# A change to a kernel

A Trainium2 kernel in raw Bass. Each change is traced through the code before it is run; then its result is given, and at the end why.

## The inputs

From the reference program:

~~~python
kernel_name = 'mk_flamingo_gated_d1_seqx_r8_4c9a9f'
~~~

The reference program's inputs, by name, type and shape:

~~~text
x: float32 [4, 256, 256]
ctx_2048: float32 [4, 256, 256]
g_xattn: float32 [1]
g_ffn: float32 [1]
L0_ffn_w_gate_up: float32 [1408, 256]
L0_ffn_w_down: float32 [256, 704]
~~~

## The kernel

This version passes the check below. Parts that the changes do not touch are left out, as marked.

~~~python
from contextlib import ExitStack
import concourse.bass as bass
from concourse import mybir
ALU = mybir.AluOpType
ACT = mybir.ActivationFunctionType
AX = mybir.AxisListType
F32 = mybir.dt.float32
BF16 = mybir.dt.bfloat16
P = 128
POST = 6
X_LINKS = 3
START = 1
BANK = 512
RING = 3
UNITS = 6
W_EARLY = 6
W_LATE = [("spread", 0), ("turn", 6), ("spread", 1), ("turn", 7), ("spread", 2), ("turn", 8), ("spread", 3)]
ORDER = [("early", 0), ("early", 4), ("late", 0), ("early", 8), ("early", 12), ("late", 8)]
O_SLOT = [0, 2, 1, 3]
EARLY_UNITS = [(0,), (1,)]
LATE_UNITS = [(0, 1), (2, 3)]
def score_unit(m, late, u):
    return 3 * (m - 1) + 2 + u if late else 3 * m + u
def W_CHUNKS(w1T, w2T):
    chunks = []
    for first in (0, 4, 8):
        ts = range(first, min(first + 4, 11))
        for c in range(2):
            chunks.append(([lambda g, d, t=t, c=c: g[:, t, c * P:(c + 1) * P] for t in ts],
                           w1T[:, c, ts[0] * P:(ts[-1] + 1) * P], ts[-1] + 1))
    for first in (0, 2, 4):
        chunks.append(([lambda g, d, t=t, i=i: d[:, t, i * P:(i + 1) * P] for i in (first, first + 1) for t in range(2)],
                       w2T[:, first:first + 2, :].rearrange("p c n -> p (c n)"), 13))
    return chunks
def SCALE_CHUNKS(sw1_row, sw2_row):
    return [(range(0, 4), sw1_row[:, 0:4 * P]), (range(4, 8), sw1_row[:, 4 * P:8 * P]),
            (range(8, 11), sw1_row[:, 8 * P:11 * P]), (range(11, 13), sw2_row[:, :])]
ROUND = 1.5 * 2.0**23
QMAX = 127.0
QUANT_EPS = 1e-8
LN_EPS = 1e-5
MASKED = -1e30
def flamingo_gated_block(nc, x, ctx, g_xattn, g_ffn, w_gate_up, w_down, out):
    B, S, D = x.shape
    T = B * S // P
    QT = S // P
    HD = 16
    H = D // HD
    I = w_down.shape[1]
    OT = 2 * I // P
    DT = D // P
    IC = -(-I // P)
    SLOTS = P // HD
    SCALE = float(HD) ** -0.5
# ... lines 55 to 57 left out
    out_t = out.rearrange("b (t p) d -> p (b t) d", p=P)
    wgu_t = w_gate_up.rearrange("(t p) d -> p t d", p=P)
    wd_t = w_down.rearrange("(t p) i -> p t i", p=P)
    with ExitStack() as stack:
        def sb(name, shape, dt=F32):
            return stack.enter_context(nc.sbuf_tensor(name, shape, dt))
        def sem(name):
            return stack.enter_context(nc.semaphore(name))
        x_sb = sb("x_sb", [P, T, D])
        ctx_sb = sb("ctx_sb", [P, T, D])
        x1 = sb("x1", [P, T, D])
# ... lines 69 to 73 left out
        sw2_row = sb("sw2_row", [P, D])
# ... lines 75 to 106 left out
        gates = sb("gates", [P, 2])
        tg = sb("tg", [P, 2])
# ... lines 109 to 122 left out
        sh = sb("sh", [P, 2])
        rsh = sb("rsh", [P, 2])
        qh = sb("qh", [P, 2])
        o_sb = sb("o_sb", [P, 2, D])
# ... lines 127 to 131 left out
        gu = k_room[:, 0:4 * I].rearrange("p (e n) -> p e n", e=2)
        th = k_room[:, 4 * I:6 * I].rearrange("p (e n) -> p e n", e=2)
        hv = k_room[:, 6 * I:8 * I].rearrange("p (e n) -> p e n", e=2)
        hw = k_room[:, 8 * I:10 * I].rearrange("p (e n) -> p e n", e=2)
        psum = stack.enter_context(nc.psum_tensor("psum", [P, 8 * BANK], F32))
        def banks(first, n, used=None):
            return psum[:, first * BANK:first * BANK + (used or n * BANK)]
        ps_scores = [banks(0, 2), banks(2, 2)]
# ... lines 140 to 150 left out
        ps_h_turn = banks(6, 2, IC * P)
        ps_y = psum[:, 8 * BANK - D:8 * BANK]
        s = {n: sem(n) for n in """x_in x_in_late ctx_in ctx_in_late gates_in wgu_in wd_in nm_rows nm_rows_late o_out
            pool_own ident_made q_padded mask_made hr_padded tg_made
            stats1 mean1 rstd1_made q_ready q1_made qr_made q2_made q3_made q_turned q_stacked
            k_permuted k1_made kr_made k2_made k3_made k_copied k_turned k_stacked
            score_ready score_free nm_split nm_turned nmT_made nm_late_turned nmT_late_made
            w_max w_scaled w_inv w_round w_turned w_taken w_late_turned w_late_taken
            st_ready st_free probs_ready probs_free v_ready oT_made o_turned o_taken post mean2 cmax_made
            eps2 rstd2_made x_links qx_made xr_made x_scaled xq_made xq_turned xqT_made
            gu_ready gu_scaled tanh_done hv_made hw_made hmax_made h_scales qh_made hr_made h_turned hqT_made
            y_ready y_scaled o_scaled o_made o_free""".split()}
        block = stack.enter_context(nc.Block())
        def tile(ap, n):
            return ap[:, bass.ds(n, 1)].squeeze(1) if not isinstance(n, int) else ap[:, n]
        def heads(ap):
            return ap.rearrange("p (h d) -> p h d", d=HD)
        @block.sync
        def _(sp):
            sp.dma_start(x_sb[:, 0:T // 2, :], x_t[:, 0:T // 2, :]).then_inc(s["x_in"], 16)
            sp.dma_start(x_sb[:, T // 2:T, :], x_t[:, T // 2:T, :]).then_inc(s["x_in_late"], 16)
            sp.dma_start(gates[:, 0:1], g_xattn.unsqueeze(0).to_broadcast([P, 1])).then_inc(s["gates_in"], 16)
            sp.dma_start(gates[:, 1:2], g_ffn.unsqueeze(0).to_broadcast([P, 1])).then_inc(s["gates_in"], 16)
            sp.dma_start(wgu_sb[:, :, :], wgu_t).then_inc(s["wgu_in"], 16)
            sp.dma_start(wd_sb[:, :, 0:I], wd_t).then_inc(s["wd_in"], 16)
            groups = [(nmT, 0, T - QT, "nmT_made", "nm_rows"), (nmT_late, T - QT, T, "nmT_late_made", "nm_rows_late")]
            for src, first, end, made, arrived in groups:
                sp.wait_ge(s[made], 1)
                sp.wait_ge(s["score_ready"], 3 * end)
                for part in range(3):
                    row = 5 * HD + part
                    sp.dma_start(q_stack[row:row + 1, first:end, :, :].rearrange("p t h r -> p (t h) r"),
                                 src[:, part, :]).then_inc(s[arrived], 16)
            with sp.Fori(0, T // 2) as i:
                for e in range(2):
                    n = 2 * i + e
                    sp.wait_ge(s["o_made"], n + 3)
                    sp.dma_start(tile(out_t, n), o_sb[:, e, :]).then_inc(s["o_out"], 16)
                    sp.wait_ge(s["o_out"], 16 * n + 16)
                    sp.sem_inc(s["o_free"], 1)
        @block.gpsimd
        def _(pool):
            own = [0]
            def const(ins):
                ins.then_inc(s["pool_own"], 1)
                own[0] += 1
                pool.wait_ge(s["pool_own"], own[0])
            pool.sem_inc(s["score_free"], 2)
            pool.sem_inc(s["st_free"], 2)
            pool.sem_inc(s["probs_free"], RING)
            pool.sem_inc(s["o_made"], 2)
            pool.sem_inc(s["o_free"], 2)
            for n in ("q_turned", "q3_made", "hr_made", "h_turned", "y_ready", "y_scaled", "oT_made", "o_taken",
                      "o_turned"):
# ... lines 205 to 211 left out
            const(pool.affine_select(out=ident[:, :], in_=ident[:, :], compare_op=ALU.not_equal, fill=1.0, base=0,
                                     pattern=[[1, P]], channel_multiplier=-1))
            pool.tensor_scalar(ident_b[:, :], ident[:, :], 1.0, None, ALU.mult).then_inc(s["ident_made"], 1)
            def k_split(n, e):
                k, rest = k_perm[:, n], k_rest[:, e]
                if n >= 2:
                    pool.wait_ge(s["k_turned"], n - 1)
                pool.tensor_scalar(k_parts[:, e, 0], k, 1.0, None, ALU.mult).then_inc(s["k1_made"], 1)
                pool.wait_ge(s["k1_made"], n + 1)
                pool.tensor_tensor(rest, k, k_parts[:, e, 0], ALU.subtract).then_inc(s["kr_made"], 1)
                pool.wait_ge(s["kr_made"], n + 1)
                pool.tensor_scalar(k_parts[:, e, 1], rest, 1.0, None, ALU.mult).then_inc(s["k2_made"], 1)
                pool.wait_ge(s["k2_made"], n + 1)
                pool.tensor_tensor(k_parts[:, e, 2], rest, k_parts[:, e, 1], ALU.subtract).then_inc(s["k3_made"], 1)
                pool.wait_ge(s["k3_made"], n + 1)
            def v_copy(n):
                pool.tensor_scalar(v_aug[:, n, :, 0:HD], heads(ctx_sb[:, n]), tg[:, 0:1], None,
                                   ALU.mult).then_inc(s["v_ready"], 1)
            def rstd(half):
                ts = slice(half * T // 2, (half + 1) * T // 2)
                pool.wait_ge(s["mean1"], (half + 1) * T // 2)
                const(pool.tensor_scalar(rstd1[:, ts], mv1[:, ts, 1], LN_EPS, None, ALU.add))
                pool.tensor_tensor(rstd1[:, ts], rstd1[:, ts], neg_half[:, ts], ALU.pow).then_inc(s["rstd1_made"], 1)
            rstd(0)
            pool.wait_ge(s["k_permuted"], 1)
            k_split(0, 0)
            rstd(1)
            k_split(1, 1)
            const(pool.memset(causal_all[:, :, :], 0.0))
            const(pool.affine_select(out=causal_all[:, :, :], in_=causal_all[:, :, :], compare_op=ALU.is_ge,
                                     fill=MASKED, base=0, pattern=[[0, 4], [-1, P]], channel_multiplier=1))
            const(pool.memset(causal_late[:, :, 0, :], 0.0))
            pool.tensor_scalar(causal_late[:, :, 1, :], causal_all[:, 0:2, :], 1.0, None,
                               ALU.mult).then_inc(s["mask_made"], 1)
            pool.wait_ge(s["k_permuted"], 2)
            k_split(2, 0)
            const(pool.memset(wd_sb[:, :, I:IC * P], ROUND))
            for n in range(3, T):
                k_split(n, n % 2)
                pool.wait_ge(s["w_inv"], 1)
                for t in range(3 * (n - 3), min(3 * (n - 2), OT + DT)):
                    w = wgu_sb[:, t, :] if t < OT else wd_sb[:, t - OT, 0:I]
                    pool.tensor_scalar(w, w, winv[:, t:t + 1], ROUND, ALU.mult, ALU.add).then_inc(s["w_round"], 1)
            assert 3 * (T - 3) >= OT + DT
            const(pool.memset(v_aug[:, :, :, HD:32], 0.0))
            const(pool.memset(v_aug[:, :, :, HD], 1.0))
            pool.wait_ge(s["tg_made"], 1)
            for n in range(T):
                v_copy(n)
            pool.memset(hr[:, :, I:IC * P], ROUND).then_inc(s["hr_padded"], 1)
            def rstd_x(b):
                two = slice(QT * b, QT * b + QT)
                pool.wait_ge(s["eps2"], b + 1)
                pool.tensor_tensor(rstd2[:, two], rstd2[:, two], neg_half[:, two], ALU.pow).then_inc(s["rstd2_made"], 1)
# ... lines 266 to 280 left out
            def times_up(n, e):
                pool.wait_ge(s["hv_made"], n + 1)
                if n >= 2:
                    pool.wait_ge(s["hr_made"], START + n - 1)
                pool.tensor_tensor(hw[:, e, :], hv[:, e, :], gu[:, e, I:2 * I], ALU.mult).then_inc(s["hw_made"], 1)
            def residual(n, e):
                pool.wait_ge(s["y_scaled"], START + n + 1)
                pool.wait_ge(s["o_free"], n + 1)
                pool.tensor_tensor(o_sb[:, e, :], y_sb[:, e, :], sw2_row[:, :], ALU.mult).then_inc(s["o_scaled"], 1)
                pool.wait_ge(s["o_scaled"], n + 1)
                pool.tensor_tensor(o_sb[:, e, :], o_sb[:, e, :], tile(x1, n), ALU.add).then_inc(s["o_made"], 1)
            pool.wait_ge(s["w_late_taken"], len(W_LATE))
            for n in range(T + 2):
                if n < T:
                    times_up(n, n % 2)
                if n >= 2:
                    residual(n - 2, n % 2)
        @block.scalar
        def _(act):
            halves = [(slice(0, T // 2), "ctx_in"), (slice(T // 2, T), "ctx_in_late")]
            for ts, arrived in halves:
                act.dma_start(ctx_sb[:, ts, :], ctx_t[:, ts, :]).then_inc(s[arrived], 16)
            for ts, arrived in halves:
                act.wait_ge(s[arrived], 16)
                act.copy(k_perm[:, ts, :].rearrange("p t (d h) -> p t d h", h=H),
                         ctx_sb[:, ts, :].rearrange("p t (h d) -> p t d h", d=HD)).then_inc(s["k_permuted"], 1)
            act.wait_ge(s["gates_in"], 32)
            act.activation(tg[:, :], gates[:, :], ACT.Tanh).then_inc(s["tg_made"], 1)
            act.wait_ge(s["q_padded"], 1)
            def q1(n, e):
                act.wait_ge(s["q_ready"], n + 1)
                if not isinstance(n, int) or n >= 2:
                    act.wait_ge(s["q_turned"], START + n - 1)
                act.copy(q_parts[:, e, 0:3], q_ln[:, e].unsqueeze(1).to_broadcast([P, 3, D])).then_inc(s["q1_made"], 1)
            def q2(n, e):
                act.wait_ge(s["qr_made"], n + 1)
                act.copy(q_parts[:, e, 3:5], q_rest[:, e].unsqueeze(1).to_broadcast([P, 2, D])).then_inc(s["q2_made"], 1)
            def stack_q(n):
                act.wait_ge(s["q_turned"], START + n + 1)
                act.copy(tile(q_stack, n), ps_q_turn).then_inc(s["q_stacked"], 1)
            def stack_k(n):
                act.wait_ge(s["k_turned"], n + 1)
                act.copy(tile(k_stack, n), ps_k_turn).then_inc(s["k_stacked"], 1)
            def split_step(n, e):
                known = isinstance(n, int)
                if not known or n < T - 2:
                    q1(n + 2, e)
                if not known or n < T - 1:
                    stack_q(n + 1)
                if not known or n < T - 2:
                    q2(n + 2, e)
                if not known or n < T - 1:
                    stack_k(n + 1)
            q1(0, 0)
            q2(0, 0)
            split_step(-1, 1)
            with act.Fori(0, T // 2 - 2) as i:
                for e in range(2):
                    split_step(2 * i + e, e)
            for n in range(T - 4, T):
                split_step(n, n % 2)
            for c, (_, dst, _) in enumerate(W_CHUNKS(w1T, w2T)[:W_EARLY]):
                act.wait_ge(s["w_turned"], c + 1)
                act.activation(dst, ps_w[c % 2][:, 0:dst.shape[-1]], ACT.Copy, bias=-ROUND).then_inc(s["w_taken"], 1)
                if c == 1:
                    act.wait_ge(s["nm_turned"], 1)
                    act.copy(nmT[:, :, :], ps_nm[0:(T - QT) * H]).then_inc(s["nmT_made"], 1)
            def exponentials(b):
                for u in range(UNITS):
                    n = UNITS * b + u
                    act.wait_ge(s["st_ready"], n + 1)
                    act.wait_ge(s["probs_free"], n + 1)
                    act.activation(probs[:, u % RING, :], ps_scores[u % 2], ACT.Exp, scale=SCALE).then_inc(s["st_free"], 1)
                    if u == 2 and (not isinstance(b, int) or b >= 2):
                        round_x(b - 2)
            def round_x(b):
                act.wait_ge(s["qx_made"], b + 1)
                for t in range(QT):
                    c = tile(cen, QT * b + t)
                    act.activation(c, c, ACT.Copy, scale=qx[:, bass.ds(QT * b + t, 1)], bias=ROUND).then_inc(
                        s["xr_made"], 1)
# ... lines 362 to 371 left out
            def tanh(n, e):
                act.wait_ge(s["gu_scaled"], n + 1)
                if not isinstance(n, int) or n >= 2:
                    act.wait_ge(s["hv_made"], n - 1)
                act.activation(th[:, e, :], gu[:, e, 0:I], ACT.Tanh,
                               scale=sx_half[:, bass.ds(n, 1)]).then_inc(s["tanh_done"], 1)
            def round_h(n, e):
                act.wait_ge(s["qh_made"], n + 1)
                if not isinstance(n, int) or n >= 2:
                    act.wait_ge(s["h_turned"], START + n - 1)
                act.activation(hr[:, e, 0:I], hw[:, e, :], ACT.Copy, scale=qh[:, e:e + 1],
                               bias=ROUND).then_inc(s["hr_made"], 1)
            def take_h(n, e):
                act.wait_ge(s["h_turned"], START + n + 1)
                if not isinstance(n, int) or n >= 2:
                    act.wait_ge(s["y_ready"], START + n - 1)
                act.activation(hqT[:, e, :], ps_h_turn, ACT.Copy, bias=-ROUND).then_inc(s["hqT_made"], 1)
            def scale_y(n, e):
                act.wait_ge(s["y_ready"], START + n + 1)
                act.wait_ge(s["o_made"], n + 1)
                act.activation(y_sb[:, e, :], ps_y, ACT.Copy, scale=sh[:, e:e + 1]).then_inc(s["y_scaled"], 1)
            def ffn_step(n, e):
                known = isinstance(n, int)
                if not known or n < T:
                    tanh(n, e)
                if not known or n >= 2:
                    scale_y(n - 2, e)
                if not known or 1 <= n <= T:
                    round_h(n - 1, 1 - e)
                    take_h(n - 1, 1 - e)
            act.wait_ge(s["hr_padded"], 1)
            ffn_step(0, 0)
            ffn_step(1, 1)
            with act.Fori(1, T // 2) as i:
                for e in range(2):
                    ffn_step(2 * i + e, e)
            ffn_step(T, 0)
            ffn_step(T + 1, 1)
        @block.vector
        def _(dve):
            for half, arrived in enumerate(("x_in", "x_in_late")):
                ts = range(half * T // 2, (half + 1) * T // 2)
                dve.wait_ge(s[arrived], 16)
                for t in ts:
                    dve.bn_stats(bn1[:, t], x_sb[:, t]).then_inc(s["stats1"], 1)
                for t in ts:
                    dve.wait_ge(s["stats1"], t + 1)
                    dve.bn_aggr(mv1[:, t], bn1[:, t]).then_inc(s["mean1"], 1)
            def ln(n, e):
                if not isinstance(n, int) or n >= 2:
                    dve.wait_ge(s["q2_made"], n - 1)
                m = tile(mv1, n)
                dve.tensor_scalar(q_ln[:, e].rearrange("p (d h) -> p d h", h=H),
                                  tile(x_sb, n).rearrange("p (h d) -> p d h", d=HD), m[:, 0:1], rstd1[:, bass.ds(n, 1)],
                                  ALU.subtract, ALU.mult).then_inc(s["q_ready"], 1)
            def q_remainder(n, e):
                dve.wait_ge(s["q1_made"], n + 1)
                if not isinstance(n, int) or n >= 2:
                    dve.wait_ge(s["q3_made"], START + n - 1)
                dve.tensor_tensor(q_rest[:, e], q_ln[:, e], q_parts[:, e, 0],
                                  ALU.subtract).then_inc(s["qr_made"], 1)
            def q3(n, e):
                dve.wait_ge(s["q2_made"], n + 1)
                dve.tensor_tensor(q_parts[:, e, 6], q_rest[:, e], q_parts[:, e, 3],
                                  ALU.subtract).then_inc(s["q3_made"], 1)
            def copy_k(n, e):
                dve.wait_ge(s["k2_made"], n + 1)
                dve.tensor_copy(k_parts[:, e, 3:7:3], k_parts[:, e, 0].unsqueeze(1).to_broadcast([P, 2, D])).then_inc(
                    s["k_copied"], 1)
                dve.tensor_copy(k_parts[:, e, 4], k_parts[:, e, 1]).then_inc(s["k_copied"], 1)
            def row_max(m, late, half):
                for u in LATE_UNITS[half] if late else EARLY_UNITS[half]:
                    g = score_unit(m, late, u)
                    nh = 4 if late else 8
                    dve.wait_ge(s["score_ready"], g + 1)
                    dve.tensor_reduce(tile(neg_max, m)[:, nh * u:nh * u + nh],
                                      ps_scores[u % 2].rearrange("p (h k) -> p h k", h=nh), AX.X, ALU.max,
                                      negate=True).then_inc(s["score_free"], 1)
            def split_step(n, e):
                known = isinstance(n, int)
                if not known or n < T - 2:
                    q_remainder(n + 2, e)
                if not known or n >= 0:
                    row_max(n, e == 1, 0)
                if not known or n < T - 2:
                    q3(n + 2, e)
                if not known or n < T - 3:
                    ln(n + 3, 1 - e)
                if not known or n >= 0:
                    row_max(n, e == 1, 1)
                if not known or n < T - 2:
                    copy_k(n + 2, e)
            dve.wait_ge(s["rstd1_made"], 1)
            ln(0, 0)
            ln(1, 1)
            q_remainder(0, 0)
            q3(0, 0)
            copy_k(0, 0)
            split_step(-1, 1)
            dve.wait_ge(s["wgu_in"], 16)
            dve.tensor_reduce(wmax[:, 0:OT], wgu_sb[:, :, :], AX.X, ALU.max,
                              apply_absolute_value=True).then_inc(s["w_max"], 1)
            dve.wait_ge(s["wd_in"], 16)
            dve.tensor_reduce(wmax[:, OT:OT + DT], wd_sb[:, :, 0:I], AX.X, ALU.max,
                              apply_absolute_value=True).then_inc(s["w_max"], 1)
            dve.wait_ge(s["w_max"], 2)
            dve.tensor_scalar(wscale[:, :], wmax[:, :], 1.0 / QMAX, QUANT_EPS, ALU.mult,
                              ALU.max).then_inc(s["w_scaled"], 1)
            dve.wait_ge(s["w_scaled"], 1)
            dve.reciprocal(winv[:, :], wscale[:, :]).then_inc(s["w_inv"], 1)
            dve.wait_ge(s["rstd1_made"], 2)
            def split_max(first, end):
                ts = slice(first, end)
                done = 4 if first else 0
                dve.wait_ge(s["score_free"], 3 * end + 2)
                dve.tensor_copy(nm_parts[:, 0, ts], neg_max[:, ts, :]).then_inc(s["nm_split"], 1)
                dve.wait_ge(s["nm_split"], done + 1)
                dve.tensor_tensor(nm_rest[:, ts, :], neg_max[:, ts, :], nm_parts[:, 0, ts],
                                  ALU.subtract).then_inc(s["nm_split"], 1)
                dve.wait_ge(s["nm_split"], done + 2)
                dve.tensor_copy(nm_parts[:, 1, ts], nm_rest[:, ts, :]).then_inc(s["nm_split"], 1)
                dve.wait_ge(s["nm_split"], done + 3)
                dve.tensor_tensor(nm_parts[:, 2, ts], nm_rest[:, ts, :], nm_parts[:, 1, ts],
                                  ALU.subtract).then_inc(s["nm_split"], 1)
            with dve.Fori(0, T // 2 - 2) as i:
                for e in range(2):
                    split_step(2 * i + e, e)
            for n in range(T - 4, T):
                split_step(n, n % 2)
                if n == T - QT - 1:
                    split_max(0, T - QT)
            split_max(T - QT, T)
            dve.wait_ge(s["nm_late_turned"], 1)
            dve.tensor_copy(nmT_late[:, :, :], ps_nm_late[0:QT * H]).then_inc(s["nmT_late_made"], 1)
            dve.wait_ge(s["tg_made"], 1)
            for k, (kind, c) in enumerate(W_LATE):
                dve.wait_ge(s["w_late_turned"], k + 1)
                if kind == "turn":
# ... lines 510 to 518 left out
            def scale_x(b):
                two = slice(QT * b, QT * b + QT)
                own = [0]
                def link(ins):
                    ins.then_inc(s["x_links"], 1)
                    own[0] += 1
                    dve.wait_ge(s["x_links"], X_LINKS * b + own[0])
# ... lines 526 to 528 left out
                link(dve.reciprocal(rsx[:, two], sx[:, two]))
                dve.tensor_tensor(qx[:, two], rstd2[:, two], rsx[:, two], ALU.mult).then_inc(s["qx_made"], 1)
                assert own[0] == X_LINKS
            def quantise_x(b):
                two = slice(QT * b, QT * b + QT)
                dve.wait_ge(s["xr_made"], QT * b + QT)
                dve.tensor_scalar(xq[:, two, :], cen[:, two, :], ROUND, None, ALU.subtract).then_inc(s["xq_made"], 1)
            def attention_out(b):
                own = [0]
                def link(ins):
                    ins.then_inc(s["post"], 1)
                    own[0] += 1
                    dve.wait_ge(s["post"], POST * b + own[0])
                dve.wait_ge(s["probs_free"], UNITS * b + UNITS + RING)
                if b > 0:
                    dve.wait_ge(s["o_turned"], START + QT * b)
                dve.tensor_copy(oT[:, :, :], ps_o[b % 2]).then_inc(s["oT_made"], 1)
                if b > 0:
                    scale_x(b - 1)
                if b == B - 1:
                    quantise_x(b - 1)
                dve.wait_ge(s["o_turned"], START + QT * b + QT)
                link(dve.reciprocal(rden[:, :, :], ps_att[b % 2][:, :, :, HD]))
                dve.tensor_tensor(att[:, :, :, :], ps_att[b % 2][:, :, :, 0:HD],
                                  rden[:, :, :].unsqueeze(3).to_broadcast([P, QT, H, HD]),
                                  ALU.mult).then_inc(s["o_taken"], 1)
                dve.wait_ge(s["o_taken"], START + b + 1)
                two = slice(QT * b, QT * b + QT)
                link(dve.tensor_tensor(x1[:, two, :], att[:, :, :, :].rearrange("p t h d -> p t (h d)"),
# ... lines 558 to 560 left out
                for t in range(QT):
                    dve.bn_stats(bn2[:, t], tile(x1, QT * b + t)).then_inc(s["post"], 1)
                own[0] += QT
                dve.wait_ge(s["post"], POST * b + own[0])
                for t in range(QT):
                    dve.bn_aggr(mv2[:, t], bn2[:, t]).then_inc(s["mean2"], 1)
                dve.wait_ge(s["mean2"], QT * b + QT)
                dve.tensor_scalar(rstd2[:, two], mv2[:, :, 1], LN_EPS, None, ALU.add).then_inc(s["eps2"], 1)
                for t in range(QT):
                    dve.tensor_scalar(tile(cen, QT * b + t), tile(x1, QT * b + t),
# ... lines 571 to 580 left out
            quantise_x(B - 1)
            dve.tensor_tensor(sxx[:, :], sx[:, :], sx[:, :], ALU.mult).then_inc(s["x_scaled"], 1)
            dve.tensor_scalar(sx_half[:, :], sx[:, :], 0.5, None, ALU.mult).then_inc(s["x_scaled"], 1)
            dve.wait_ge(s["x_scaled"], 2)
            dve.tensor_scalar(h_unit[:, :], sxx[:, :], 0.5, None, ALU.mult).then_inc(s["x_scaled"], 1)
            dve.tensor_scalar(h_unit_q[:, :], sxx[:, :], 0.5 / QMAX, None, ALU.mult).then_inc(s["x_scaled"], 1)
            dve.wait_ge(s["x_scaled"], 4)
            dve.wait_ge(s["w_late_taken"], len(W_LATE))
            def scale_gu(n, e):
                dve.wait_ge(s["gu_ready"], n + 1)
                if not isinstance(n, int) or n >= 2:
                    dve.wait_ge(s["hw_made"], n - 1)
                dve.tensor_tensor(gu[:, e, :], ps_gu[e], sw1_row[:, :], ALU.mult).then_inc(s["gu_scaled"], 1)
            def silu_part(n, e):
                dve.wait_ge(s["tanh_done"], n + 1)
                dve.scalar_tensor_tensor(out=hv[:, e, :], in0=th[:, e, :], scalar=1.0, in1=gu[:, e, 0:I],
                                         op0=ALU.add, op1=ALU.mult).then_inc(s["hv_made"], 1)
            def max_h(n, e):
                dve.wait_ge(s["hw_made"], n + 1)
                dve.tensor_reduce(hmax[:, e:e + 1], hw[:, e, :], AX.X, ALU.max,
                                  apply_absolute_value=True).then_inc(s["hmax_made"], 1)
            def scale_h(n, e):
                if not isinstance(n, int) or n >= 2:
                    dve.wait_ge(s["y_scaled"], START + n - 1)
                dve.wait_ge(s["hmax_made"], n + 1)
                dve.tensor_scalar(sh[:, e:e + 1], hmax[:, e:e + 1], h_unit_q[:, bass.ds(n, 1)], QUANT_EPS, ALU.mult,
                                  ALU.max).then_inc(s["h_scales"], 1)
            def invert_h(n, e):
                if not isinstance(n, int) or n >= 2:
                    dve.wait_ge(s["hr_made"], START + n - 1)
                dve.wait_ge(s["h_scales"], 2 * n + 1)
                dve.reciprocal(rsh[:, e:e + 1], sh[:, e:e + 1]).then_inc(s["h_scales"], 1)
                dve.wait_ge(s["h_scales"], 2 * n + 2)
                dve.tensor_scalar(qh[:, e:e + 1], rsh[:, e:e + 1], h_unit[:, bass.ds(n, 1)], None,
                                  ALU.mult).then_inc(s["qh_made"], 1)
            def ffn_step(n, e):
                known = isinstance(n, int)
                if not known or n < T:
                    scale_gu(n, e)
                if not known or n >= 1:
                    max_h(n - 1, 1 - e)
                    scale_h(n - 1, 1 - e)
                    invert_h(n - 1, 1 - e)
                if not known or n < T:
                    silu_part(n, e)
            ffn_step(0, 0)
            ffn_step(1, 1)
            with dve.Fori(1, T // 2) as i:
                for e in range(2):
                    ffn_step(2 * i + e, e)
            ffn_step(T, 0)
        @block.tensor
        def _(pe):
            pe.wait_ge(s["ident_made"], 1)
            def turn_k(n, e):
                pe.wait_ge(s["k3_made"], n + 1)
                pe.wait_ge(s["k_copied"], 2 * n + 2)
                if not isinstance(n, int) or n > 0:
                    pe.wait_ge(s["k_stacked"], n)
                for h in range(H):
                    last = pe.transpose(ps_k_turn[:, h, :],
                                        k_parts[:, e, :, :].rearrange("p s (d h) -> p (s d) h", h=H)[:, :, h],
                                        ident_b[:, :])
                last.then_inc(s["k_turned"], 1)
            def turn_q(n, e):
                pe.wait_ge(s["q3_made"], START + n + 1)
                if not isinstance(n, int) or n > 0:
                    pe.wait_ge(s["q_stacked"], n)
                for h in range(H):
                    last = pe.transpose(ps_q_turn[:, h, :],
                                        q_parts[:, e, :, :].rearrange("p s (d h) -> p (s d) h", h=H)[:, :, h],
                                        ident_b[:, :])
                last.then_inc(s["q_turned"], 1)
            def scores(m, late, half):
                for u in LATE_UNITS[half] if late else EARLY_UNITS[half]:
                    pe.wait_ge(s["score_free"], score_unit(m, late, u) + 1)
# ... lines 657 to 670 left out
                    last.then_inc(s["score_ready"], 1)
            def split_step(n, e):
                if not isinstance(n, int) or n < T - 1:
                    turn_q(n + 1, 1 - e)
                else:
                    pe.wait_ge(s["q_stacked"], T)
                pe.wait_ge(s["k_stacked"], n + 1)
                scores(n, e == 1, 0)
                if not isinstance(n, int) or n < T - 1:
                    turn_k(n + 1, 1 - e)
                scores(n, e == 1, 1)
            turn_k(0, 0)
            turn_q(0, 0)
            pe.wait_ge(s["mask_made"], 1)
            with pe.Fori(0, T // 2 - 1) as i:
                for e in range(2):
                    split_step(2 * i + e, e)
            split_step(T - 2, 0)
            chunks = W_CHUNKS(w1T, w2T)
            def turn_w(c, to):
                blocks, _, rounded = chunks[c]
                pe.wait_ge(s["w_round"], rounded)
                for j, blk in enumerate(blocks):
                    last = pe.transpose(to[:, j * P:(j + 1) * P], blk(wgu_sb, wd_sb), ident[:, :])
                return last
            def spread(c, to):
                for j, t in enumerate(SCALE_CHUNKS(sw1_row, sw2_row)[c][0]):
                    last = pe.matmul(to[:, j * P:(j + 1) * P], wscale[:, t:t + 1].to_broadcast([P, P]),
                                     ident[:, :], start=True, stop=True)
                return last
            def late_weights(k):
                if k == 1:
                    pe.wait_ge(s["nmT_late_made"], 1)
                if k >= 2:
                    pe.wait_ge(s["w_late_taken"], k - 1)
                kind, c = W_LATE[k]
                (turn_w if kind == "turn" else spread)(c, ps_late[k % 2]).then_inc(s["w_late_turned"], 1)
            def turn_max(to, first, end):
                for part in range(3):
                    last = pe.transpose(to[0:(end - first) * H, part, :],
                                        nm_parts[:, part, first:end].rearrange("p t h -> p (t h)"), ident_b[:, :])
                return last
# ... lines 713 to 755 left out
            def turn_o(b):
                pe.wait_ge(s["oT_made"], START + b + 1)
                for t in range(QT):
                    for four in range(4):
                        last = pe.transpose(ps_att[b % 2][:, t, 4 * four:4 * four + 4, :].rearrange("p h d -> p (h d)"),
                                            oT[:, O_SLOT[four], t * P:(t + 1) * P], ident[:, :])
                    last.then_inc(s["o_turned"], 1)
# ... lines 763 to 771 left out
            for b in range(B):
                for u in range(UNITS):
# ... lines 774 to 780 left out
                    if u == 0 and b > 1:
                        pe.wait_ge(s["o_taken"], START + b - 1)
                    values(b, u)
                    if b == 0 and 1 + u < len(W_LATE):
# ... lines 785 to 787 left out
            turn_o(B - 1)
            def turn_x(to, ts):
                for i, t in enumerate(ts):
                    for c in range(DT):
                        last = pe.transpose(to[:, i, c, :], xq[:, t, c * P:(c + 1) * P], ident_b[:, :])
                last.then_inc(s["xq_turned"], 1)
            def gate_up(n, e):
                pe.wait_ge(s["gu_scaled"], n - 1) if not isinstance(n, int) or n >= 2 else None
                for at in range(0, 2 * I, BANK):
                    to = min(at + BANK, 2 * I)
                    for c in range(DT):
                        last = pe.matmul(ps_gu[e][:, at:to], tile(xqT, n)[:, c, :], w1T[:, c, at:to],
                                         start=(c == 0), stop=(c == DT - 1))
                last.then_inc(s["gu_ready"], 1)
            def turn_h(n, e):
                pe.wait_ge(s["hr_made"], START + n + 1)
                pe.wait_ge(s["y_scaled"], START + n)
                for c in range(IC):
                    last = pe.transpose(ps_h_turn[:, c * P:(c + 1) * P], hr[:, e, c * P:(c + 1) * P], ident[:, :])
                last.then_inc(s["h_turned"], 1)
            def down(n, e):
                pe.wait_ge(s["hqT_made"], n + 1)
                for c in range(IC):
                    last = pe.matmul(ps_y, hqT[:, e, c * P:(c + 1) * P], w2T[:, c, :],
                                     start=(c == 0), stop=(c == IC - 1), skip_group_check=True)
                last.then_inc(s["y_ready"], 1)
            def ffn_step(n, e):
                turn_h(n, e)
                if not isinstance(n, int) or n < T - 3:
                    gate_up(n + 3, 1 - e)
                down(n, e)
            pe.wait_ge(s["xq_made"], B - 1)
            pe.wait_ge(s["o_taken"], START + B - 1)
            turn_x(ps_x_turn, range(T - QT))
            pe.wait_ge(s["st_free"], UNITS * B + 2)
            pe.wait_ge(s["xqT_made"], 1)
            gate_up(0, 0)
            pe.wait_ge(s["xq_made"], B)
            pe.wait_ge(s["o_taken"], START + B)
            turn_x(ps_x_late, range(T - QT, T))
            gate_up(1, 1)
            gate_up(2, 0)
            pe.wait_ge(s["xqT_made"], 2)
            with pe.Fori(0, T // 2 - 2) as i:
                for e in range(2):
                    ffn_step(2 * i + e, e)
            for n in range(T - 4, T):
                ffn_step(n, n % 2)
_INS = ["x", "ctx_2048", "g_xattn", "g_ffn", "L0_ffn_w_gate_up", "L0_ffn_w_down"]
_OUTS = [((4, 256, 256), "float32")]
def kernel(**inputs):
    import numpy as _np
    import concourse.bacc as _bacc
    from concourse import mybir as _mybir
    from concourse.bass_utils import run_bass_kernel_spmd as _run
    nc = _bacc.Bacc("TRN2", target_bir_lowering=False, num_devices=1)
    arrays, args = {}, []
    for name in _INS:
        a = _np.ascontiguousarray(inputs[name])
        arrays[f"in_{name}_dram"] = a
        args.append(nc.dram_tensor(f"in_{name}_dram", a.shape, _mybir.dt.from_np(a.dtype), kind="ExternalInput").ap())
    for i, (shape, dtype) in enumerate(_OUTS):
        dt = _mybir.dt.from_np(_np.dtype(dtype))
        args.append(nc.dram_tensor(f"out_{i}_dram", shape, dt, kind="ExternalOutput").ap())
# ... lines 852 to 855 left out
~~~

## The check

Each version is built for the chip and then run in the instruction-level simulator with its race detector on. The run must end, and the outputs must be finite and agree with the reference within bounds. A version can fail by a data race, a semaphore race, a deadlock, NaN or inf, wrong values, a read of memory that it has not written, or a refusal by the build. The simulator fills memory that was never written with NaN and refuses most reads of bytes that still belong to an earlier tile.

## Change 1, to the kernel above

~~~diff
--- before.py
+++ after.py
@@ -158,8 +158,8 @@
             w_max w_scaled w_inv w_round w_turned w_taken w_late_turned w_late_taken
             st_ready st_free probs_ready probs_free v_ready oT_made o_turned o_taken post mean2 cmax_made
             eps2 rstd2_made x_links qx_made xr_made x_scaled xq_made xq_turned xqT_made
-            gu_ready gu_scaled tanh_done hv_made hw_made hmax_made h_scales qh_made hr_made h_turned hqT_made
-            y_ready y_scaled o_scaled o_made o_free""".split()}
+            gu_ready gu_scaled tanh_done hv_made hw_made hmax_made sh_made rsh_made qh_made hr_made h_turned hqT_made
+            y_ready y_scaled o_scaled o_made o_free last_scaled last_made""".split()}
         block = stack.enter_context(nc.Block())
         def tile(ap, n):
             return ap[:, bass.ds(n, 1)].squeeze(1) if not isinstance(n, int) else ap[:, n]
@@ -181,13 +181,18 @@
                     row = 5 * HD + part
                     sp.dma_start(q_stack[row:row + 1, first:end, :, :].rearrange("p t h r -> p (t h) r"),
                                  src[:, part, :]).then_inc(s[arrived], 16)
-            with sp.Fori(0, T // 2) as i:
+            def store(n, e):
+                sp.dma_start(tile(out_t, n), o_sb[:, e, :]).then_inc(s["o_out"], 16)
+                sp.wait_ge(s["o_out"], 16 * n + 16)
+                sp.sem_inc(s["o_free"], 1)
+            with sp.Fori(0, T - 3, 2) as n:
                 for e in range(2):
-                    n = 2 * i + e
-                    sp.wait_ge(s["o_made"], n + 3)
-                    sp.dma_start(tile(out_t, n), o_sb[:, e, :]).then_inc(s["o_out"], 16)
-                    sp.wait_ge(s["o_out"], 16 * n + 16)
-                    sp.sem_inc(s["o_free"], 1)
+                    sp.wait_ge(s["o_made"], n + e + 3)
+                    store(n + e, e)
+            sp.wait_ge(s["o_made"], T + 1)
+            store(T - 2, 0)
+            sp.wait_ge(s["last_made"], 1)
+            store(T - 1, 1)
         @block.gpsimd
         def _(pool):
             own = [0]
@@ -235,18 +240,19 @@
             rstd(0)
             pool.wait_ge(s["k_permuted"], 1)
             k_split(0, 0)
+            k_split(1, 1)
             rstd(1)
-            k_split(1, 1)
             const(pool.memset(causal_all[:, :, :], 0.0))
             const(pool.affine_select(out=causal_all[:, :, :], in_=causal_all[:, :, :], compare_op=ALU.is_ge,
                                      fill=MASKED, base=0, pattern=[[0, 4], [-1, P]], channel_multiplier=1))
             const(pool.memset(causal_late[:, :, 0, :], 0.0))
             pool.tensor_scalar(causal_late[:, :, 1, :], causal_all[:, 0:2, :], 1.0, None,
                                ALU.mult).then_inc(s["mask_made"], 1)
-            pool.wait_ge(s["k_permuted"], 2)
             k_split(2, 0)
             const(pool.memset(wd_sb[:, :, I:IC * P], ROUND))
             for n in range(3, T):
+                if n == T // 2:
+                    pool.wait_ge(s["k_permuted"], 2)
                 k_split(n, n % 2)
                 pool.wait_ge(s["w_inv"], 1)
                 for t in range(3 * (n - 3), min(3 * (n - 2), OT + DT)):
@@ -290,8 +296,8 @@
                 pool.wait_ge(s["o_scaled"], n + 1)
                 pool.tensor_tensor(o_sb[:, e, :], o_sb[:, e, :], tile(x1, n), ALU.add).then_inc(s["o_made"], 1)
             pool.wait_ge(s["w_late_taken"], len(W_LATE))
-            for n in range(T + 2):
-                if n < T:
+            for n in range(T + 1):
+                if n < T - 1:
                     times_up(n, n % 2)
                 if n >= 2:
                     residual(n - 2, n % 2)
@@ -300,12 +306,12 @@
             halves = [(slice(0, T // 2), "ctx_in"), (slice(T // 2, T), "ctx_in_late")]
             for ts, arrived in halves:
                 act.dma_start(ctx_sb[:, ts, :], ctx_t[:, ts, :]).then_inc(s[arrived], 16)
-            for ts, arrived in halves:
+            def permute_k(half):
+                ts, arrived = halves[half]
                 act.wait_ge(s[arrived], 16)
                 act.copy(k_perm[:, ts, :].rearrange("p t (d h) -> p t d h", h=H),
                          ctx_sb[:, ts, :].rearrange("p t (h d) -> p t d h", d=HD)).then_inc(s["k_permuted"], 1)
-            act.wait_ge(s["gates_in"], 32)
-            act.activation(tg[:, :], gates[:, :], ACT.Tanh).then_inc(s["tg_made"], 1)
+            permute_k(0)
             act.wait_ge(s["q_padded"], 1)
             def q1(n, e):
                 act.wait_ge(s["q_ready"], n + 1)
@@ -333,10 +339,16 @@
                     stack_k(n + 1)
             q1(0, 0)
             q2(0, 0)
-            split_step(-1, 1)
-            with act.Fori(0, T // 2 - 2) as i:
+            q1(1, 1)
+            q2(1, 1)
+            permute_k(1)
+            stack_q(0)
+            stack_k(0)
+            act.wait_ge(s["gates_in"], 32)
+            act.activation(tg[:, :], gates[:, :], ACT.Tanh).then_inc(s["tg_made"], 1)
+            with act.Fori(0, T - 5, 2) as n:
                 for e in range(2):
-                    split_step(2 * i + e, e)
+                    split_step(n + e, e)
             for n in range(T - 4, T):
                 split_step(n, n % 2)
             for c, (_, dst, _) in enumerate(W_CHUNKS(w1T, w2T)[:W_EARLY]):
@@ -394,29 +406,32 @@
                 known = isinstance(n, int)
                 if not known or n < T:
                     tanh(n, e)
-                if not known or n >= 2:
-                    scale_y(n - 2, e)
-                if not known or 1 <= n <= T:
+                    if not known or n >= 2:
+                        scale_y(n - 2, e)
+                if not known or n >= 1:
                     round_h(n - 1, 1 - e)
+                    if known and n == T:
+                        scale_y(T - 2, 0)
                     take_h(n - 1, 1 - e)
             act.wait_ge(s["hr_padded"], 1)
             ffn_step(0, 0)
             ffn_step(1, 1)
-            with act.Fori(1, T // 2) as i:
+            with act.Fori(2, T - 1, 2) as n:
                 for e in range(2):
-                    ffn_step(2 * i + e, e)
+                    ffn_step(n + e, e)
             ffn_step(T, 0)
-            ffn_step(T + 1, 1)
         @block.vector
         def _(dve):
-            for half, arrived in enumerate(("x_in", "x_in_late")):
-                ts = range(half * T // 2, (half + 1) * T // 2)
-                dve.wait_ge(s[arrived], 16)
-                for t in ts:
+            def stats(first, end):
+                for t in range(first, end):
                     dve.bn_stats(bn1[:, t], x_sb[:, t]).then_inc(s["stats1"], 1)
-                for t in ts:
+            def aggregate(first, end):
+                for t in range(first, end):
                     dve.wait_ge(s["stats1"], t + 1)
                     dve.bn_aggr(mv1[:, t], bn1[:, t]).then_inc(s["mean1"], 1)
+            dve.wait_ge(s["x_in"], 16)
+            stats(0, T // 2)
+            aggregate(0, T // 2)
             def ln(n, e):
                 if not isinstance(n, int) or n >= 2:
                     dve.wait_ge(s["q2_made"], n - 1)
@@ -465,7 +480,11 @@
             ln(0, 0)
             ln(1, 1)
             q_remainder(0, 0)
+            dve.wait_ge(s["x_in_late"], 16)
+            stats(T // 2, T - 2)
             q3(0, 0)
+            stats(T - 2, T)
+            aggregate(T // 2, T)
             copy_k(0, 0)
             split_step(-1, 1)
             dve.wait_ge(s["wgu_in"], 16)
@@ -493,9 +512,9 @@
                 dve.wait_ge(s["nm_split"], done + 3)
                 dve.tensor_tensor(nm_parts[:, 2, ts], nm_rest[:, ts, :], nm_parts[:, 1, ts],
                                   ALU.subtract).then_inc(s["nm_split"], 1)
-            with dve.Fori(0, T // 2 - 2) as i:
+            with dve.Fori(0, T - 5, 2) as n:
                 for e in range(2):
-                    split_step(2 * i + e, e)
+                    split_step(n + e, e)
             for n in range(T - 4, T):
                 split_step(n, n % 2)
                 if n == T - QT - 1:
@@ -604,13 +623,13 @@
                     dve.wait_ge(s["y_scaled"], START + n - 1)
                 dve.wait_ge(s["hmax_made"], n + 1)
                 dve.tensor_scalar(sh[:, e:e + 1], hmax[:, e:e + 1], h_unit_q[:, bass.ds(n, 1)], QUANT_EPS, ALU.mult,
-                                  ALU.max).then_inc(s["h_scales"], 1)
+                                  ALU.max).then_inc(s["sh_made"], 1)
             def invert_h(n, e):
                 if not isinstance(n, int) or n >= 2:
                     dve.wait_ge(s["hr_made"], START + n - 1)
-                dve.wait_ge(s["h_scales"], 2 * n + 1)
-                dve.reciprocal(rsh[:, e:e + 1], sh[:, e:e + 1]).then_inc(s["h_scales"], 1)
-                dve.wait_ge(s["h_scales"], 2 * n + 2)
+                dve.wait_ge(s["sh_made"], n + 1)
+                dve.reciprocal(rsh[:, e:e + 1], sh[:, e:e + 1]).then_inc(s["rsh_made"], 1)
+                dve.wait_ge(s["rsh_made"], n + 1)
                 dve.tensor_scalar(qh[:, e:e + 1], rsh[:, e:e + 1], h_unit[:, bass.ds(n, 1)], None,
                                   ALU.mult).then_inc(s["qh_made"], 1)
             def ffn_step(n, e):
@@ -623,12 +642,26 @@
                     invert_h(n - 1, 1 - e)
                 if not known or n < T:
                     silu_part(n, e)
-            ffn_step(0, 0)
-            ffn_step(1, 1)
-            with dve.Fori(1, T // 2) as i:
+            scale_gu(0, 0)
+            scale_gu(1, 1)
+            silu_part(0, 0)
+            silu_part(1, 1)
+            max_h(0, 0)
+            scale_h(0, 0)
+            invert_h(0, 0)
+            with dve.Fori(2, T - 1, 2) as n:
                 for e in range(2):
-                    ffn_step(2 * i + e, e)
+                    ffn_step(n + e, e)
+            dve.wait_ge(s["hv_made"], T)
+            dve.wait_ge(s["hr_made"], START + T - 2)
+            dve.tensor_tensor(hw[:, 1, :], hv[:, 1, :], gu[:, 1, I:2 * I], ALU.mult).then_inc(s["hw_made"], 1)
             ffn_step(T, 0)
+            dve.wait_ge(s["y_ready"], START + T)
+            dve.wait_ge(s["o_free"], T)
+            dve.scalar_tensor_tensor(out=o_sb[:, 1, :], in0=ps_y, scalar=sh[:, 1:2], in1=sw2_row[:, :],
+                                     op0=ALU.mult, op1=ALU.mult).then_inc(s["last_scaled"], 1)
+            dve.wait_ge(s["last_scaled"], 1)
+            dve.tensor_tensor(o_sb[:, 1, :], o_sb[:, 1, :], x1[:, T - 1], ALU.add).then_inc(s["last_made"], 1)
         @block.tensor
         def _(pe):
             pe.wait_ge(s["ident_made"], 1)
@@ -682,9 +715,9 @@
             turn_k(0, 0)
             turn_q(0, 0)
             pe.wait_ge(s["mask_made"], 1)
-            with pe.Fori(0, T // 2 - 1) as i:
+            with pe.Fori(0, T - 3, 2) as n:
                 for e in range(2):
-                    split_step(2 * i + e, e)
+                    split_step(n + e, e)
             split_step(T - 2, 0)
             chunks = W_CHUNKS(w1T, w2T)
             def turn_w(c, to):
@@ -822,15 +855,15 @@
             pe.wait_ge(s["st_free"], UNITS * B + 2)
             pe.wait_ge(s["xqT_made"], 1)
             gate_up(0, 0)
+            gate_up(1, 1)
             pe.wait_ge(s["xq_made"], B)
             pe.wait_ge(s["o_taken"], START + B)
             turn_x(ps_x_late, range(T - QT, T))
-            gate_up(1, 1)
             gate_up(2, 0)
             pe.wait_ge(s["xqT_made"], 2)
-            with pe.Fori(0, T // 2 - 2) as i:
+            with pe.Fori(0, T - 5, 2) as n:
                 for e in range(2):
-                    ffn_step(2 * i + e, e)
+                    ffn_step(n + e, e)
             for n in range(T - 4, T):
                 ffn_step(n, n % 2)
 _INS = ["x", "ctx_2048", "g_xattn", "g_ffn", "L0_ffn_w_gate_up", "L0_ffn_w_down"]
~~~

### Trace

1. Hunks in order.
   - Semaphores: `h_scales` becomes `sh_made`/`rsh_made`; `last_scaled` and `last_made` are new.
   - SP: `store`, with a stepped loop and two peeled stores (`o_sb`, `o_made`, `o_out`, `o_free`).
   - Pool: `k_split(1, 1)` goes before `rstd(1)`, the `k_permuted` 2 wait moves to n == 4, and the FFN loop loses `times_up(7)` and `residual(7)`.
   - ACT: `permute_k(1)` and the gates' Tanh move later, q1/q2 of tile 1 run before `stack_q(0)`, and `scale_y(7)` is gone with `scale_y(6)` moved.
   - DVE: late statistics move past `q_remainder(0, 0)`; new FFN prologue; DVE makes the last `hw` and the last output tile.
   - PE: stepped loops, and `gate_up(1, 1)` moves before the `xq_made` B wait.

2. Sizes: B=4, S=256, D=256 give T=8, QT=2, H=16. The chunk lists end at 11 and 13, so OT=11, I=704, IC=6. Stepped loops: `Fori(0, T - 3, 2)` visits 0, 2, 4, so tiles 0..5, as `Fori(0, 3)` did with 2i+e. `Fori(0, T - 5, 2)` visits 0, 2, so tiles 0..3. `Fori(2, T - 1, 2)` visits 2, 4, 6, so tiles 2..7. `n + e` remains a loop expression, so `isinstance(n, int)` still tells the loop from peeled calls. Coverage is the same as before.

3. SP. `o_made` starts at 2 from Pool, and Pool's `residual` now runs for 0..6, so it ends at 9. In the loop, tile 0 waits for 3 and tile 5 for 8; the peeled tile 6 waits `T + 1` = 9. Tile 7 waits `last_made` 1, which only DVE increments. `o_out` is waited at 16n+16 after each DMA, with one DMA in flight, the last at 128. All of these are reachable.

4. Front end, Pool. Does `k_split` read `k_perm` before it is written? `permute_k(0)` writes tiles 0..3 and sets `k_permuted` to 1. Splits 0, 1, 2 and 3 lie in that half; n == T // 2 = 4 waits for 2 before `k_split(4, 0)`. `k_parts` slot 0 is rewritten by split 2 behind `k_turned` 1, as before. Every byte is written before its read.

5. Front end, possible cycle. Pool's `rstd(1)` waits `mean1` 8, and DVE now makes that after `q3(0, 0)`.
   - DVE: `rstd1_made` 1, ln 0 and 1, `q_remainder(0)` (`q1_made` 1), `x_in_late`, `q3(0)` (`q2_made` 1), aggregates, `copy_k(0)` (`k2_made` 1), then `split_step(-1, 1)`: `q1_made` 2, `q2_made` 2, `ln(2, 0)`, `copy_k(1)` (`k2_made` 2).
   - ACT: q1(0), q2(0) (`qr_made` 1), q1(1), q2(1) (`qr_made` 2, from DVE's `split_step(-1, 1)`), `permute_k(1)`, `stack_q(0)` (`q_turned` START+1).
   - Pool reaches `k_split(1, 1)` before it blocks in `rstd(1)`.
   
   Up to the aggregates DVE needs from Pool only `rstd(0)`, so `mean1` reaches 8 and Pool goes on. PE's `turn_k(0)` needs `k3_made` 1 and `k_copied` 2, and `turn_q(0)` needs `q3_made` START+1; all come. No cycle.

6. Late `rstd1`: `ln(2)` and, in the first trip, `ln(3)` use the first half. `dve.wait_ge(s["rstd1_made"], 2)` still stands before the loop, and `ln(4)` comes at n=1. `bn_aggr` for t waits `stats1` t+1, and one in-order engine raises it: 4 after the first half, 8 after both late calls. Ordered.

7. Gates. Tanh runs after `stack_k(0)`. The readers of `tg` are Pool's `v_copy`, behind `tg_made` 1, and DVE, behind the same wait. The two gate DMAs are issued without a preceding SP wait, so `gates_in` reaches 32. Tile 4's split needs `k_permuted` 2, which ACT gives before `stack_q(0)` and independently of Pool's later work.

8. PE's early `gate_up(1, 1)`. It reads `xqT` tile 1, part of the 6 tiles turned first, behind `xqT_made` 1. Does `ps_gu[1]` lie over a bank still holding attention 3, whose `o_taken` START+B wait now comes later? The definitions are left out, so only the printed code counts.
   - `gate_up(3)` writes `ps_gu[1]` after `turn_h(0)` without waiting for `take_h(0)`, so `ps_gu[1]` is apart from `banks(6, 2, IC * P)` and falls within banks 0..5.
   - `turn_x(ps_x_late, ...)` was directly followed by `gate_up(1, 1)` with no wait on its evacuation, so `ps_x_late` is apart from `ps_gu[1]`. It is also what the START+B wait guards, which points to attention 3's banks being 6 and 7.
   - `ps_x_turn` waits START+B-1, matching attention 2's banks 4 and 5; both that wait and `xqT_made` 1 precede `gate_up(1)`.
   - Scores hold banks 0..3 and are released by `st_free` UNITS*B+2, also earlier.
   
   The printed waits agree with no overlap; the hidden definitions leave a small remainder.

9. FFN prologue. DVE does `scale_gu(0)`, `scale_gu(1)`, `silu_part(0)`, `silu_part(1)` and then the maximum of tile 0. `silu_part(1)` needs `tanh_done` 2; ACT's `ffn_step(1, 1)` does `tanh(1)` before `round_h(0)`. `gu_ready` 2 comes from PE before its waits, and `quantise_x(B - 1)` precedes on DVE. `hw_made` 1 comes from Pool after `hv_made` 1. It advances.

10. Split semaphore: `scale_h(n)` raises `sh_made` to n+1, the reciprocal waits n+1 and raises `rsh_made` to n+1, and the final scale waits that. Same-engine read-after-write is thus waited on, which the Trainium skill's VectorE page requires in place of trusting the DRAIN.

11. The last `hw`, on DVE. Two engines now increment `hw_made`: could a wait be met by the wrong one? `ffn_step(7)` runs `max_h(6)`, which waits `hw_made` 7, all of Pool's, before DVE adds the eighth; `max_h(7)` waits 8. Unambiguous. Inputs: `hv_made` 8 covers `hv` slot 1; `gu` slot 1 is covered through `gu_scaled` 8, tanh 7 and `tanh_done` 8. The overwrite of slot 1 needs round_h(5) done: `hr_made` START+6 is exactly rounds 0..5. Max 5 finished through `hmax_made`.

12. ACT tail. At n=T: `round_h(7, 1)`, `scale_y(6, 0)`, `take_h(7, 1)`. `turn_h(7)` needs `hr_made` START+8 and `y_scaled` START+7, both issued before `take_h(7)` waits. `qh_made` 8 needs `y_scaled` START+6 (scales 0..5) and `hr_made` START+6, so it does not depend on `scale_y(6)`. `scale_y(6)` needs `o_made` 7, meaning residuals 0..4. No remaining wait asks for `y_scaled` START+8.

13. Last output. `y_ready` START+8 follows `down(7)`, PE's final work, so no matmul meets the DVE read of bank 7; ACT's `take_h(7)` read ended before `hqT_made` 8. `scalar_tensor_tensor` has one PSUM tensor, one SBUF tensor and an SBUF pointer scalar, so VectorE's one-PSUM-input limit is kept. `sh` slot 1 is tile 7's, complete through `sh_made`. `sw2_row` is ready by `w_late_taken`. `o_free` 8 = 2 + stores 0..5, so store 5 has left `o_sb` slot 1; Pool's residual 6 is slot 0. `last_scaled` 1 is waited before the add; `x1[:, T - 1]` was linked with a wait in its own step.

14. Weighing: counts, slots and orders close. The riskiest new access is `gate_up(1, 1)` writing `ps_gu[1]` before the START+B wait; `pe.wait_ge(s["o_taken"], START + B - 1)` with `xqT_made` 1 closes it on the layout the printed waits imply. The forecast is a pass.

Verdict before the run: it passes the check (chance of passing: 88 in 100).

### Result

The version passed the check.

## Why change 1 passed

A near version failed with a semaphore race:

~~~text
SemaphoreRace: DVE (I-1140) increments semaphore 183:o_scaled from 7 to 8 and is not ordered after Pool (I-372)'s wait for it >= 7, which can be met by Pool (I-370) (incremented it to 7) and also by this update: on hardware the wait may pass after either.
~~~

From that version to this one:

~~~diff
--- before.py
+++ after.py
@@ -160,5 +160,5 @@
             eps2 rstd2_made x_links qx_made xr_made x_scaled xq_made xq_turned xqT_made
             gu_ready gu_scaled tanh_done hv_made hw_made hmax_made sh_made rsh_made qh_made hr_made h_turned hqT_made
-            y_ready y_scaled o_scaled o_made o_free""".split()}
+            y_ready y_scaled o_scaled o_made o_free last_scaled last_made""".split()}
         block = stack.enter_context(nc.Block())
         def tile(ap, n):
@@ -182,11 +182,16 @@
                     sp.dma_start(q_stack[row:row + 1, first:end, :, :].rearrange("p t h r -> p (t h) r"),
                                  src[:, part, :]).then_inc(s[arrived], 16)
-            with sp.Fori(0, T // 2) as i:
+            def store(n, e):
+                sp.dma_start(tile(out_t, n), o_sb[:, e, :]).then_inc(s["o_out"], 16)
+                sp.wait_ge(s["o_out"], 16 * n + 16)
+                sp.sem_inc(s["o_free"], 1)
+            with sp.Fori(0, T - 3, 2) as n:
                 for e in range(2):
-                    n = 2 * i + e
-                    sp.wait_ge(s["o_made"], n + 3)
-                    sp.dma_start(tile(out_t, n), o_sb[:, e, :]).then_inc(s["o_out"], 16)
-                    sp.wait_ge(s["o_out"], 16 * n + 16)
-                    sp.sem_inc(s["o_free"], 1)
+                    sp.wait_ge(s["o_made"], n + e + 3)
+                    store(n + e, e)
+            sp.wait_ge(s["o_made"], T + 1)
+            store(T - 2, 0)
+            sp.wait_ge(s["last_made"], 1)
+            store(T - 1, 1)
         @block.gpsimd
         def _(pool):
@@ -655,7 +660,7 @@
             dve.wait_ge(s["o_free"], T)
             dve.scalar_tensor_tensor(out=o_sb[:, 1, :], in0=ps_y, scalar=sh[:, 1:2], in1=sw2_row[:, :],
-                                     op0=ALU.mult, op1=ALU.mult).then_inc(s["o_scaled"], 1)
-            dve.wait_ge(s["o_scaled"], T)
-            dve.tensor_tensor(o_sb[:, 1, :], o_sb[:, 1, :], x1[:, T - 1], ALU.add).then_inc(s["o_made"], 1)
+                                     op0=ALU.mult, op1=ALU.mult).then_inc(s["last_scaled"], 1)
+            dve.wait_ge(s["last_scaled"], 1)
+            dve.tensor_tensor(o_sb[:, 1, :], o_sb[:, 1, :], x1[:, T - 1], ALU.add).then_inc(s["last_made"], 1)
         @block.tensor
         def _(pe):
~~~

The likeliest place to break is the handover of the last output tile from Pool to DVE. DVE's tile 7 is held by `dve.wait_ge(s["y_ready"], START + T)` and `dve.wait_ge(s["o_free"], T)`. An `o_free` of 8 is the opening 2 plus stores 0 to 5. `y_ready` follows `take_h(7)`, and the preceding `scale_y(6)` needs only `o_made` 7, which is residuals 0 to 4. Nothing orders DVE behind Pool's residual 6.

In the near version DVE incremented `o_scaled` there. The message says Pool's wait for 7 can be met by Pool's own update or by DVE's. With the count at 6, DVE's increment could release Pool's add before its multiply finished. The rule behind the message is that an increment which another instruction's wait does not count, but which could meet it in place of a counted one, must be ordered after that wait or after the increments that the wait counts.

`last_scaled` has one increment and one wait, both on DVE. `last_made` does the same for SP: `o_made` comes from Pool alone, `sp.wait_ge(s["o_made"], T + 1)` means residual 6, and `store(T - 1, 1)` waits `last_made`. A similar race on `o_made` in the near version is likely, but the message shown does not report it.

`hw_made` may have two producers: its printed waits are DVE's own, and `max_h(6)` waits for 7 before DVE adds the eighth.

On a chip. No chip run of this version is shown, and a pass in the simulator leaves that open.

The trace in hindsight. The forecast was right. Step 3 (`last_made` "which only DVE increments"), step 11 on `hw_made` and step 13 on `o_free` 8 carry the verdict. Recounted: `o_made` ends at 2 + 7 = 9, `hr_made` START+6 is rounds 0 to 5, and `o_free` 8 covers stores 0 to 5.

The trace did not ask why `o_scaled` could not serve both engines, and it named `gate_up(1, 1)` as the riskiest access instead. Step 8 rested on left-out bank definitions, inferred from the printed waits. The pass settles that doubt for the simulator only.

To carry over. When the last trip of a pipelined loop moves to another engine, check for each semaphore it increments whether every engine's earlier waits on it, or the increments those waits count, are already ordered before; if not, the moved trip needs such an order or its own semaphore.
